# A change to a kernel

A Trainium2 kernel in raw Bass. Each change is traced through the code before it is run; then its result is given, and at the end why.

## The inputs

From the reference program:

~~~python
kernel_name = 'mk_xattn_ffn_d1_seqx_r2_6088c4'
~~~

The reference program's inputs, by name, type and shape:

~~~text
x: float32 [2, 2048, 512]
ctx_1024: float32 [2, 128, 512]
mask_Bx1xSxS2_fk0: float32 [2, 1, 2048, 128]
L0_xattn_wq_w: float32 [512, 512]
L0_xattn_wq_b: float32 [512]
L0_xattn_wk_w: float32 [512, 512]
L0_xattn_wk_b: float32 [512]
L0_xattn_wv_w: float32 [512, 512]
L0_xattn_wv_b: float32 [512]
L0_xattn_wo_w: float32 [512, 512]
L0_xattn_wo_b: float32 [512]
L0_ffn_w_freq_real: float32 [512, 512]
L0_ffn_w_freq_imag: float32 [512, 512]
L0_ffn_bias: float32 [512]
~~~

## The kernel

This version passes the check below. Parts that the changes do not touch are left out, as marked.

~~~python
from contextlib import ExitStack
import concourse.bass as bass
from concourse import mybir
ALU = mybir.AluOpType
ACT = mybir.ActivationFunctionType
AX = mybir.AxisListType
F32 = mybir.dt.float32
F32R = mybir.dt.float32r
F16 = mybir.dt.float16
D = 512
NB = 2
S = 2048
KEYS = 128
# ... lines 14 to 37 stand in the diff
        mid = {
            0: [("WO", c - 2, 0)],
            1: [("WO", c - 2, 1)],
            2: [("FF", c - 3, 0)],
# ... lines 42 to 48 stand in the diff
        lates = list(range(base + len(mid), len(fills)))
        items = []
        if 0 <= v - 2 < NS:
# ... lines 52 to 55 left out
        if 0 <= v - 3 < NS:
            items += [("PV", v - 3)]
        items += [("G", n) for n in lates]
        slots[v] = (items, held, mids)
# ... lines 60 to 75 stand in the diff
        def sem(name):
            return stack.enter_context(nc.semaphore(name))
        base = 16512
        top = nc.sbuf_usable_end
        stack.enter_context(nc.sbuf_tensor("arena", [128, (top - base) // 4 - 16], F32))
        pos = [base]
        def sb(name, shape, dt, where=None):
            n = 2 if dt == F16 else 4
            for s in shape[1:]:
                n *= s
            n = (n + 31) // 32 * 32
            a = pos[0] if where is None else where
            if where is None:
                pos[0] += n
# ... lines 90 to 154 stand in the diff
        A, PB, CX, G = bank[0:2], bank[2:4], bank[4], bank[5:8]
        d_x = [sem(f"d_x{i}") for i in range(NX)]
        d_m = [sem(f"d_m{i}") for i in range(NM)]
        d_q = [sem(f"d_q{i}") for i in range(2)]
# ... lines 159 to 182 stand in the diff
        x_d = x.rearrange("b (c t p) d -> p (b c) t d", t=2, p=128)
        m_d = mask.rearrange("b o (c t p) k -> p (b o c) t k", t=2, p=128)
        o_d = out.rearrange("b (n p) d -> p (b n) d", p=128)
        def w_view(w):
            return w.rearrange("(k p) n -> p k n", p=128)
        block = stack.enter_context(nc.Block())
        @block.sync
        def _(sp):
            def load_x(c):
# ... lines 192 to 222 stand in the diff
                    sp.dma_start_transpose(dst[:, t], src[:, t]).then_inc(d_t2[t], 16)
            def store(c, t):
                n = tile_of(c, t)
                sp.wait_ge(g_free, at["FF", c, t] + 1)
# ... lines 227 to 278 stand in the diff
            for i in range(NO):
                sp.wait_ge(d_o[i], 16 * len(range(i, 2 * NC, NO)))
        @block.tensor
        def _(pe):
            def split_mm(o, pairs):
                mm = []
                for (h, l), (m, n) in pairs:
                    mm += [(h, m), (h, n), (l, m)]
                for i, (a, b) in enumerate(mm):
                    last = pe.matmul(o, a, b, start=(i == 0), stop=(i == len(mm) - 1))
                return last
            def full_mm(o, pairs):
# ... lines 291 to 296 stand in the diff
                o = G[n % 3]
                if n >= 3:
                    pe.wait_ge(g_free, n - 2)
                if kind == "CT":
                    if c == 0:
                        pe.wait_ge(d_eye, 16)
                        pe.wait_ge(d_cx, 16)
                    for k in range(4):
# ... lines 305 to 315 stand in the diff
                elif kind == "U":
                    pe.wait_ge(p_l, 6 if c < 2 else 12)
                    pe.wait_ge(d_tb, 16)
                    u, dt = divmod(c, 2)
                    pairs = []
                    for part in range(2):
                        for k in range(2):
                            lhs = lp[:, 4 * (2 * u + part), 256 * k + 128 * dt:256 * k + 128 * dt + 128]
                            pairs.append((lhs, tb[:, 2 * part + k, :]))
                    last = full_mm(o[:], pairs)
                elif kind == "M":
                    pe.wait_ge(g_free, at["U", 3] + 1)
# ... lines 328 to 338 stand in the diff
                    pe.wait_ge(p_cl, 4 * c + 4)
                    g = slice(128 * f, 128 * f + 128)
                    last = split_mm(o[:], [((ch[:, c % 2, k, g], cl[:, c % 2, k, g]), (woh[:, k, :], wol[:, k, :]))
                                           for k in range(4)])
                elif kind == "FF":
                    pe.wait_ge(g_free, at["M", 3] + 1)
                    pe.wait_ge(d_t2[f], 32 * (c + 1))
                    last = split_mm(o[:], [((x1h[:, f, k, :], x1l[:, f, k, :]), (mh[:, k, :], ml[:, k, :]))
                                           for k in range(4)])
                last.then_inc(g_done, 1)
# ... lines 349 to 356 stand in the diff
                    pe.wait_ge(tt_done, n - 1)
                for j in range(4):
                    last = pe.matmul(A[n % 2][:, 128 * j:128 * j + 128], qs[c % 2][0:96, g, j, 128 * t:128 * t + 128],
                                     ks[0:96, g, j, c // (NC // NB), :], start=True, stop=True)
                last.then_inc(sc_done, 1)
            def turn(s, f):
# ... lines 363 to 366 left out
                for i in range(2):
                    for t in range(2):
                        a = 256 * i + 128 * t
                        last = pe.transpose(PB[f][:, a:a + 128], zs[:, s % NZ, t, 2 * f + i, :], ident[:])
                last.then_inc(pt_done, 1)
            def weigh(s):
                c, g = divmod(s, 4)
                b = c // (NC // NB)
                pe.wait_ge(pt_copied, 2 * s + 2)
# ... lines 376 to 382 stand in the diff
                                 rzb[:, s % 2, 4 * t:4 * t + 4, :], ident[:])
                for j in range(4):
                    h = 32 * (4 * g + j)
                    last = pe.matmul(CX[32 * j:32 * j + 32, 0:256], vs[:, b, h:h + 32],
                                     pt[:, s % 2, j, :], start=True, stop=True)
                last.then_inc(pv_done, 1)
            for v in range(V0, V1):
                for item in slots[v][0]:
# ... lines 391 to 394 left out
                    elif item[0] == "PT":
                        turn(*item[1:])
                    else:
# ... lines 398 to 407 stand in the diff
                if kind == "M":
# ... lines 409 to 437 stand in the diff
                for j in range(4):
                    z = zs[:, s % NZ, t, j, :]
                    i = 4 * t + j
                    last = act.activation(z, z, ACT.Exp, bias=nbias[:, s % 4, i:i + 1], scale=-NEG,
                                          accum_out=zsum[:, s % 4, i:i + 1])
                if t == 1:
                    last.then_inc(ex_done, 1)
            def copy_pt(s, f):
# ... lines 446 to 448 left out
                act.copy(pt[:, s % 2, 2 * f:2 * f + 2, :], PB[f][:]).then_inc(pt_copied, 1)
            def copy_rec(s):
                act.wait_ge(pv_done, s + 1)
                act.copy(rec[:, s % 2, :], CX[:, 256:512]).then_inc(rc_done, 1)
            def ctx_hi(s):
                c, g = divmod(s, 4)
                act.wait_ge(cn_done, s + 1)
                if g == 0 and c >= 2:
                    act.wait_ge(g_done, at["WO", c - 2, 1] + 1)
                act.copy(ch[:, c % 2, g, :], cn[:, s % 2, :]).then_inc(ch_done, 1)
            for v in range(V0, V1):
                c, r = divmod(v, 4)
                held, mids = slots[v][1:]
                if v == -9:
                    for i in range(2):
                        k = slice(2 * i, 2 * i + 2)
                        act.wait_ge(d_wq[i], 16)
                        act.activation(wqh[:, k], wqs[:, k], ACT.Identity, scale=SQ).then_inc(w_hi, 1)
                if v == 4:
                    act.wait_ge(d_wo, 16)
                    act.activation(woh[:], wos[:], ACT.Identity, scale=SO).then_inc(w_hi, 1)
# ... lines 470 to 482 left out
                if r == 1 and 0 <= c - 2 < NC:
                    norm_hi2(c - 2, 0)
# ... lines 485 to 492 stand in the diff
                kind, c, *rest = fills[n]
                f = rest[0] if rest else 0
# ... lines 495 to 500 stand in the diff
                    last = dve.tensor_copy(cxt[:, c], src[:].rearrange("p (k n) -> p k n", k=4))
                elif kind == "V":
# ... lines 503 to 522 stand in the diff
                    if n1 >= NO:
                        dve.wait_ge(d_o[n1 % NO], 16 * (n1 // NO))
                    last = dve.scalar_tensor_tensor(out=x1[:, n1 % NO, :], in0=src[:], scalar=1.0 / SO,
                                                    in1=xs[:, c % NX, f, :], op0=ALU.mult, op1=ALU.add)
# ... lines 527 to 533 stand in the diff
                n = 2 * s + t
                c = s // 4
                dve.wait_ge(sc_done, n + 1)
                dve.wait_ge(p_ms, c + 1)
                if t == 0 and s >= NZ:
                    dve.wait_ge(pt_done, 2 * (s - NZ) + 2)
                dve.tensor_tensor(zs[:, s % NZ, t], A[n % 2][:].rearrange("p (h k) -> p h k", h=4),
                                  ms[:, c % NM, t, :].unsqueeze(1).broadcast_to([128, 4, KEYS]),
                                  ALU.mult).then_inc(tt_done, 1)
            def zero_to_neg(s):
                z = zs[:, s % NZ].rearrange("p t h k -> p (t h k)")
                dve.wait_ge(tt_done, 2 * s + 2)
                dve.scalar_tensor_tensor(out=z, in0=z, scalar=0.0, in1=z, op0=ALU.is_equal,
                                         op1=ALU.subtract).then_inc(eq_done, 1)
# ... lines 548 to 554 left out
            def ctx_norm(s):
                dve.wait_ge(rc_done, s + 1)
# ... lines 557 to 572 stand in the diff
            def mean1(c, t):
                n = tile_of(c, t)
                dve.wait_ge(s1_done, n + 1)
                dve.bn_aggr(ag1[:, c % 2, t, :], st1[:, t, :]).then_inc(a1_done, 1)
            def stats2(c, t):
# ... lines 578 to 584 stand in the diff
                dve.wait_ge(s2_done, n + 1)
                dve.bn_aggr(ag2[:, t, :], st2[:, t, :]).then_inc(a2_done, 1)
            for v in range(V0, V1):
                c, r = divmod(v, 4)
                held, mids = slots[v][1:]
                if v == -9:
                    for i in range(2):
                        k = slice(2 * i, 2 * i + 2)
                        dve.wait_ge(w_hi, i + 1)
                        dve.scalar_tensor_tensor(out=wql[:, k], in0=wqs[:, k], scalar=SQ, in1=wqh[:, k],
                                                 op0=ALU.mult, op1=ALU.subtract).then_inc(w_lo, 1)
# ... lines 596 to 598 left out
                if 0 <= v < NS:
                    zero_to_neg(v)
                if 0 <= v - 4 < NS:
# ... lines 602 to 611 stand in the diff
                tasks += [(stats1, mean1, a, t) for a in range(NC) for t in range(2) if stats_slot(a, t) == v]
                if r == 0 and 0 <= c - 2 < NC:
                    tasks.append((stats2, mean2, c - 2, 0))
                if r == 1 and 0 <= c - 2 < NC:
# ... lines 616 to 622 left out
                if v in (6, 7):
                    k = slice(2 * (v - 6), 2 * (v - 6) + 2)
                    dve.wait_ge(w_hi, 3)
                    dve.scalar_tensor_tensor(out=wol[:, k], in0=wos[:, k], scalar=SO, in1=woh[:, k],
                                             op0=ALU.mult, op1=ALU.subtract).then_inc(w_lo, 1)
        @block.gpsimd
        def _(pool):
            small = [0]
            def step(ins):
# ... lines 632 to 677 stand in the diff
                    pool.wait_ge(ex_done, s - 3)
                pool.tensor_scalar(nbias[:, s % 4, :], nmin[:, s % 4, :], NEG, None, ALU.mult).then_inc(p_nb, 1)
            def spread(s):
# ... lines 681 to 683 left out
                pool.tensor_copy(rzb[:, s % 2], rz[:, s % 4, :].unsqueeze(2).broadcast_to([128, 8, 32])).then_inc(p_rz, 1)
            def ctx_lo(s):
                c, g = divmod(s, 4)
                pool.wait_ge(ch_done, s + 1)
                pool.tensor_tensor(cl[:, c % 2, g, :], cn[:, s % 2, :], ch[:, c % 2, g, :],
                                   ALU.subtract).then_inc(p_cl, 1)
            def fold(q):
                o1, o2 = ((ALU.add, ALU.add), (ALU.subtract, ALU.add),
                          (ALU.add, ALU.subtract), (ALU.subtract, ALU.subtract))[q]
                pool.wait_ge(d_lp[q], 16)
                for i, (a, b, o) in enumerate(((0, 1, o1), (2, 3, o1), (0, 2, o2))):
                    if i == 2:
# ... lines 696 to 733 stand in the diff
    n = D // 2
    k = np.arange(n)
    p, q = k, (D - k) % D
# ... lines 737 to 748 left out
    a[:, 0], b[:, 0], c[:, 0], d[:, 0] = wi[p, n], wi[q, n], z[0], z[0]
    a[0, 0], b[0, 0] = wr[n, n], z[0, 0]
# ... lines 751 to 756 stand in the diff
    kj = np.outer(np.arange(n), np.arange(D)) % D
    c, s = np.cos(2 * np.pi * kj / D), np.sin(2 * np.pi * kj / D)
# ... lines 759 to 762 left out
def kernel(x, ctx_1024, mask_Bx1xSxS2_fk0, L0_xattn_wq_w, L0_xattn_wq_b, L0_xattn_wk_w, L0_xattn_wk_b,
           L0_xattn_wv_w, L0_xattn_wv_b, L0_xattn_wo_w, L0_xattn_wo_b, L0_ffn_w_freq_real,
           L0_ffn_w_freq_imag, L0_ffn_bias):
    import numpy as np
    import concourse.bacc as bacc
# ... lines 768 to 781 stand in the diff
    args.append(nc.dram_tensor("out_0", (NB, S, D), F32, kind="ExternalOutput").ap())
    build(nc, *args)
    r = run_bass_kernel_spmd(nc, [arrays], core_ids=[0])
    return r.results[0]["out_0"]
~~~

## The check

Each version is built for the chip and then run in the instruction-level simulator with its race detector on. The run must end, and the outputs must be finite and agree with the reference within bounds. A version can fail by a data race, a semaphore race, a deadlock, NaN or inf, wrong values, a read of memory that it has not written, or a refusal by the build. The simulator fills memory that was never written with NaN and refuses most reads of bytes that still belong to an earlier tile.

## Change 1, to the kernel above

~~~diff
--- before.py
+++ after.py
@@ -14,24 +14,32 @@
 CH = 256
 NC = NB * S // CH
 NS = 4 * NC
-V0, V1 = -16, NS + 16
+V0, V1 = -11, NS + 16
 NEG = 1e9
 MASK_SCALE = 1e-9 / 32.0 ** 0.5 / 8.0
 EPS = 1e-5
 NX = 7
-NM = 3
+NM = 4
+NT = 2
 NZ = 3
-NO = 6
+NO = 8
 SQ = 8.0
 SO = 16.0
 def plan():
     fills, slots, held = [], {}, []
     early = {
-        -10: [("CT", 0), ("CT", 1)],
+        -10: [("CT", 0)],
         -9: [("K", 0)],
-        -8: [("K", 1)],
-        -4: [("V", 0)], -3: [("V", 1)],
-        -2: [("U", 0)], 0: [("U", 1)], 1: [("U", 2)], 2: [("U", 3)], 3: [("M", 0)], 4: [("M", 1)], 5: [("M", 2)], 7: [("M", 3)],
+        -8: [("W1", 0), ("ST", 0)],
+        -7: [("Q", 0, 0), ("Q", 0, 1)],
+        -6: [("Q", 0, 2), ("Q", 0, 3)],
+        -5: [("ST", 1), ("V", 0)],
+        -4: [("Q", 1, 0), ("Q", 1, 1)],
+        -3: [("Q", 1, 2), ("Q", 1, 3)],
+        -2: [("ST", 2)],
+        0: [("CT", 1), ("K", 1)], 1: [("V", 1)],
+        3: [("U", 0)], 4: [("U", 1)], 5: [("U", 2)], 6: [("U", 3)],
+        7: [("M", 0)], 9: [("M", 1)], 10: [("M", 2)], 11: [("M", 3)],
     }
     for v in range(V0, V1):
         c, r = divmod(v, 4)
@@ -42,7 +50,7 @@
             3: [("FF", c - 3, 1)],
         }[r]
         mid = [f for f in mid if 0 <= f[1] < NC] + early.get(v, [])
-        late = [f for f in [("Q", c + 2, r)] if 0 <= f[1] < NC]
+        late = [f for f in [("Q", c + 2, r)] if 2 <= f[1] < NC]
         base = len(fills)
         fills += mid + late
         mids = list(range(base, base + len(mid)))
@@ -60,16 +68,16 @@
         held = lates
     return fills, slots
 def stats_slot(c, t):
-    return (-15, -8, -5)[c] if c < 3 else 4 * (c - 4) + 1 + t
-def norm_slot(c):
-    return (-14, -7, -4)[c] if c < 3 else 4 * (c - 4) + 3
-def lo_slot(c, t):
-    return (-13, -6, -3)[c] if c < 3 else 4 * (c - 3) + t
+    return (-10, -7, -4)[c] if c < 3 else 4 * (c - 4) + 2 + t
+def small_slot(c):
+    return (-9, -6, -3)[c] if c < 3 else 4 * (c - 3)
+def hi_slot(c):
+    return (-9, -6, -3)[c] if c < 3 else 4 * (c - 3)
+def lo_slot(c):
+    return (-8, -5, -2)[c] if c < 3 else 4 * (c - 3) + 3
 def bo_slot(c, t):
-    return (-10, -2, -1)[c] + t if c < 3 else 4 * (c - 3) + 2 * t
-def turn_slot(c):
-    return (-12, -5, -2)[c] if c < 3 else 4 * (c - 3) + 2
-def build(nc, x, ctx_in, mask, wq, bq, wk, bk, wv, bv, wo, bo, lparts, tables, bf, eye, out):
+    return c + 1 if c < 3 else 4 * (c - 3) + 2 if t == 0 else 4 * (c - 2)
+def build(nc, x, xt, ctx_in, mask, wq, bq, wk, bk, wv, bv, wo, bo, lparts, tables, bf, eye, sel, out):
     fills, slots = plan()
     at = {f: n for n, f in enumerate(fills)}
     with ExitStack() as stack:
@@ -90,65 +98,71 @@
             assert a + n <= top, (name, a + n, top)
             return nc.alloc_sbuf_tensor_at(name, shape, dt, offset=a), a
         xs, _ = sb("xs", [128, NX, 2, D], F32)
-        xn, _ = sb("xn", [128, 2, D], F32)
-        xnh, _ = sb("xnh", [128, 2, D], F16)
-        xnl, _ = sb("xnl", [128, 2, D], F16)
-        xth, _ = sb("xth", [128, 2, 2, 4, 128], F16)
-        xtl, _ = sb("xtl", [128, 2, 2, 4, 128], F16)
+        xtr, _ = sb("xtr", [128, NT, 4, CH], F32)
+        xth, _ = sb("xth", [128, 2, 4, CH], F16)
+        xtl, _ = sb("xtl", [128, 2, 4, CH], F16)
+        srow, _ = sb("srow", [128, 2, CH], F16)
+        wz, _ = sb("wz", [128, D], F16)
+        stok, _ = sb("stok", [128, 2, 2, 128], F32)
         wqh, _ = sb("wqh", [128, 4, D], F16)
         wql, _ = sb("wql", [128, 4, D], F16)
         woh, _ = sb("woh", [128, 4, D], F16)
         wol, _ = sb("wol", [128, 4, D], F16)
-        mh, _ = sb("mh", [128, 4, D], F16)
-        ml, _ = sb("ml", [128, 4, D], F16)
         qh, _ = sb("qh", [128, 2, 4, CH], F16)
         ql, _ = sb("ql", [128, 2, 4, CH], F16)
         qs0, _ = sb("qs0", [128, 4, 4, CH], F16)
-        qs1, a_qs1 = sb("qs1", [128, 4, 4, CH], F16)
+        qs1, _ = sb("qs1", [128, 4, 4, CH], F16)
         qs = [qs0, qs1]
         ks, _ = sb("ks", [128, 4, 4, NB, KEYS], F16)
         vs, _ = sb("vs", [128, NB, D], F32)
         ident, _ = sb("ident", [128, 128], F32)
         ms, _ = sb("ms", [128, NM, 2, KEYS], F32)
-        zs, a_zs = sb("zs", [128, NZ, 2, 4, KEYS], F32)
+        zs, _ = sb("zs", [128, NZ, 2, 4, KEYS], F32)
         pt, a_pt = sb("pt", [128, 2, 4, CH], F32)
-        rec, _ = sb("rec", [128, 2, CH], F32)
+        rec, a_rec = sb("rec", [128, 2, CH], F32)
         rzb, _ = sb("rzb", [128, 2, 8, 32], F32)
-        cn, _ = sb("cn", [128, 2, CH], F32)
+        cn, a_cn = sb("cn", [128, 2, CH], F32)
         ch, a_ch = sb("ch", [128, 2, 4, CH], F16)
-        cl, _ = sb("cl", [128, 2, 4, CH], F16)
-        x1, _ = sb("x1", [128, NO, D], F32)
-        x1n, _ = sb("x1n", [128, 2, D], F32)
+        cl, a_cl = sb("cl", [128, 2, 4, CH], F16)
+        x1, a_x1 = sb("x1", [128, NO, D], F32)
         x1nh, _ = sb("x1nh", [128, 2, D], F16)
         x1nl, _ = sb("x1nl", [128, 2, D], F16)
         x1h, _ = sb("x1h", [128, 2, 4, 128], F16)
         x1l, _ = sb("x1l", [128, 2, 4, 128], F16)
-        assert pos[0] == a_ch + 32768
+        mh, _ = sb("mh", [128, 4, D], F16)
+        ml, _ = sb("ml", [128, 4, D], F16)
+        assert pos[0] == a_x1 + 32768
         tb, _ = sb("tb", [128, 4, D], F32)
         bob, _ = sb("bob", [128, D], F32)
         bfb, _ = sb("bfb", [128, D], F32)
-        bqc, _ = sb("bqc", [128, 4], F32)
+        selt, _ = sb("selt", [128, 2, 128], F32)
         bkc, _ = sb("bkc", [128, 4], F32)
-        half, _ = sb("half", [128, 2], F32)
+        half, _ = sb("half", [128, 2, 2], F32)
         st1, _ = sb("st1", [128, 2, 6], F32)
         ag1, _ = sb("ag1", [128, 2, 2, 2], F32)
-        sm1, _ = sb("sm1", [128, 2, 3, 2], F32)
+        ve1, _ = sb("ve1", [128, 2], F32)
+        rs1, _ = sb("rs1", [128, 4, 2], F32)
+        h16, _ = sb("h16", [128, 2, 2], F16)
         st2, _ = sb("st2", [128, 2, 6], F32)
         ag2, _ = sb("ag2", [128, 2, 2], F32)
-        sm2, _ = sb("sm2", [128, 2, 4], F32)
+        ve2, _ = sb("ve2", [128, 2], F32)
+        rs2, _ = sb("rs2", [128, NO], F32)
+        stu, _ = sb("stu", [128, 6], F32)
+        agu, _ = sb("agu", [128, 2], F32)
         nmin, _ = sb("nmin", [128, 4, 8], F32)
         nbias, _ = sb("nbias", [128, 4, 8], F32)
         zsum, _ = sb("zsum", [128, 4, 8], F32)
         rz, _ = sb("rz", [128, 4, 8], F32)
         us, a_us = sb("us", [128, 4, D], F32)
         wvs, a_wv = sb("wvs", [128, 4, D], F32)
-        wks, _ = sb("wks", [128, 4, D], F32, a_zs)
-        cxs, _ = sb("cxs", [128, NB, D], F32, a_zs + 8192)
-        bvb, _ = sb("bvb", [128, D], F32, a_pt + 4096)
-        cxt, _ = sb("cxt", [128, NB, 4, KEYS], F32, a_pt)
-        kh, _ = sb("kh", [128, 4, NB, KEYS], F16, a_qs1)
-        kl, _ = sb("kl", [128, 4, NB, KEYS], F16, a_qs1 + 2048)
-        lp, _ = sb("lp", [128, 16, 512], F32, a_ch)
+        wks, _ = sb("wks", [128, 4, D], F32, a_pt)
+        cxs, _ = sb("cxs", [128, NB, D], F32, a_ch)
+        cxt, _ = sb("cxt", [128, NB, 4, KEYS], F32, a_cl)
+        bvb, _ = sb("bvb", [128, D], F32, a_cn)
+        bqb, _ = sb("bqb", [128, D], F32, a_rec)
+        kh, _ = sb("kh", [128, 4, NB, KEYS], F16)
+        kl, _ = sb("kl", [128, 4, NB, KEYS], F16)
+        lp, _ = sb("lp", [128, 16, 512], F32, a_x1)
         wqs, _ = sb("wqs", [128, 4, D], F32, a_us)
         wos, _ = sb("wos", [128, 4, D], F32, a_wv)
         bank = [stack.enter_context(nc.psum_tensor(f"bank{i}", [128, 512], F32)) for i in range(8)]
@@ -159,24 +173,25 @@
         d_o = [sem(f"d_o{i}") for i in range(NO)]
         d_eye, d_cx, d_wk, d_wv, d_wo, d_bb = (sem(f"d_{n}") for n in ("eye", "cx", "wk", "wv", "wo", "bb"))
         d_wq = [sem(f"d_wq{i}") for i in range(2)]
-        d_b, d_bv, d_tb, d_ks = (sem(f"d_{n}") for n in ("b", "bv", "tb", "ks"))
+        d_b, d_bv, d_tb, d_sel = (sem(f"d_{n}") for n in ("b", "bv", "tb", "sel"))
+        d_ks = [sem(f"d_ks{i}") for i in range(NB)]
+        d_xt = [sem(f"d_xt{i}") for i in range(NT)]
         d_lp = [sem(f"d_lp{i}") for i in range(4)]
-        d_t1 = [sem(f"d_t1{i}") for i in range(2)]
         d_t2 = [sem(f"d_t2{i}") for i in range(2)]
         g_done, sc_done, pt_done, pv_done = (sem(n) for n in ("g_done", "sc_done", "pt_done", "pv_done"))
         g_hi, ex_done, pt_copied, ch_done = (sem(n) for n in ("g_hi", "ex_done", "pt_copied", "ch_done"))
         w_hi, rc_done = sem("w_hi"), sem("rc_done")
-        h1_done, h2_done = sem("h1_done"), sem("h2_done")
+        h1_done, h2_done, st_done, wz_hi = (sem(n) for n in ("h1_done", "h2_done", "st_done", "wz_hi"))
         g_free, tt_done, eq_done, mn_done = (sem(n) for n in ("g_free", "tt_done", "eq_done", "mn_done"))
         rz_done, cn_done, s1_done, a1_done, s2_done, a2_done, w_lo = (
             sem(n) for n in ("rz_done", "cn_done", "s1_done", "a1_done", "s2_done", "a2_done", "w_lo"))
-        l2_done = sem("l2_done")
-        p_l1 = sem("p_l1")
-        p_const, p_ms, p_nb, p_cl, p_n1, p_xb, p_n2, p_x1b, p_sm, p_l, p_rz = (
-            sem(n) for n in ("p_const", "p_ms", "p_nb", "p_cl", "p_n1", "p_xb", "p_n2", "p_x1b", "p_sm", "p_l", "p_rz"))
+        u_done, wz_lo = sem("u_done"), sem("wz_lo")
+        p_l1, p_l2, p_zero = (sem(n) for n in ("p_l1", "p_l2", "p_zero"))
+        p_const, p_ms, p_nb, p_cl, p_st, p_xb, p_r2, p_x1b, p_sm, p_l, p_rz = (
+            sem(n) for n in ("p_const", "p_ms", "p_nb", "p_cl", "p_st", "p_xb", "p_r2", "p_x1b", "p_sm", "p_l", "p_rz"))
         hi_count = {}
         for n, f in enumerate(fills):
-            if f[0] in ("Q", "M", "K"):
+            if f[0] in ("Q", "M", "K", "W1"):
                 hi_count[n] = len(hi_count) + 1
         def tile_of(c, t):
             return 2 * c + t
@@ -192,31 +207,25 @@
                 if c >= NX:
                     sp.wait_ge(g_free, at["WO", c - NX, 1] + 1)
                 sp.dma_start(xs[:, c % NX], x_d[:, c]).then_inc(d_x[c % NX], 16)
+            def load_xt(c):
+                if c >= NT:
+                    sp.wait_ge(p_l1, c - NT + 1)
+                sp.dma_start(xtr[:, c % NT], xt[:, c]).then_inc(d_xt[c % NT], 16)
             def load_mask(c):
                 if c >= NM:
                     sp.wait_ge(tt_done, 2 * (4 * (c - NM) + 3) + 2)
                 sp.dma_start(ms[:, c % NM], m_d[:, c]).then_inc(d_m[c % NM], 16)
             def stack_q(c):
                 sp.wait_ge(g_free, at["Q", c, 3] + 1)
-                if c == 1:
-                    sp.wait_ge(d_ks, 12 * 16)
                 if c >= 2:
                     sp.wait_ge(sc_done, 2 * (4 * (c - 2) + 3) + 2)
                 for j in range(4):
                     for k, src in enumerate((qh, ql, qh)):
                         sp.dma_start(qs[c % 2][32 * k:32 * k + 32, :, j, :],
                                      src[32 * j:32 * j + 32, c % 2, :, :]).then_inc(d_q[c % 2], 16)
-            def turn_xn(c):
-                sp.wait_ge(h1_done, c + 1)
-                sp.wait_ge(p_l1, 2 * c + 2)
-                if c >= 2:
-                    sp.wait_ge(g_done, at["Q", c - 2, 3] + 1)
-                for src, dst in ((xnh, xth), (xnl, xtl)):
-                    sp.dma_start_transpose(dst[:, c % 2].rearrange("p t k n -> p (t k) n"),
-                                           src[:].rearrange("p t d -> p (t d)")).then_inc(d_t1[c % 2], 16)
             def turn_x1n(c, t):
                 n = tile_of(c, t)
-                sp.wait_ge(l2_done, n + 1)
+                sp.wait_ge(p_l2, n + 1)
                 if c >= 1:
                     sp.wait_ge(g_done, at["FF", c - 1, t] + 1)
                 for src, dst in ((x1nh, x1h), (x1nl, x1l)):
@@ -227,52 +236,66 @@
                 sp.dma_start(o_d[:, n], x1[:, n % NO, :]).then_inc(d_o[n % NO], 16)
             def load_parts(i):
                 sp.dma_start(lp[:, 4 * i:4 * i + 4, :], lparts[:, 4 * i:4 * i + 4, :]).then_inc(d_lp[i], 16)
+            def stack_k(b):
+                sp.wait_ge(g_free, at["K", b] + 1)
+                for j in range(4):
+                    for k, src in enumerate((kh, kh, kl)):
+                        sp.dma_start(ks[32 * k:32 * k + 32, :, j, b, :],
+                                     src[32 * j:32 * j + 32, :, b, :]).then_inc(d_ks[b], 16)
+            def row(v):
+                return v.rearrange("(o n) -> o n", o=1).broadcast_to([128, D])
             sp.dma_start(cxs[:], ctx_in.rearrange("b k d -> k b d")).then_inc(d_cx, 16)
             sp.dma_start(ident[:], eye).then_inc(d_eye, 16)
             sp.dma_start(wks[:], w_view(wk)).then_inc(d_wk, 16)
-            load_x(0)
-            sp.dma_start(bqc[:], bq).then_inc(d_b, 16)
             sp.dma_start(bkc[:], bk).then_inc(d_b, 16)
             for i in range(2):
                 sp.dma_start(wqs[:, 2 * i:2 * i + 2], w_view(wq)[:, 2 * i:2 * i + 2]).then_inc(d_wq[i], 16)
+            load_x(0)
+            load_xt(0)
+            sp.dma_start(selt[:], sel).then_inc(d_sel, 16)
+            sp.dma_start(bqb[:], row(bq)).then_inc(d_sel, 16)
             load_x(1)
-            sp.dma_start(bvb[:], bv.rearrange("(o n) -> o n", o=1).broadcast_to([128, D])).then_inc(d_bv, 16)
-            sp.dma_start(bob[:], bo.rearrange("(o n) -> o n", o=1).broadcast_to([128, D])).then_inc(d_bb, 16)
-            sp.dma_start(bfb[:], bf.rearrange("(o n) -> o n", o=1).broadcast_to([128, D])).then_inc(d_bb, 16)
+            load_xt(1)
             sp.dma_start(wvs[:], w_view(wv)).then_inc(d_wv, 16)
+            sp.dma_start(bvb[:], row(bv)).then_inc(d_bv, 16)
             load_mask(0)
             load_x(2)
-            load_parts(0)
-            load_parts(1)
-            sp.dma_start(tb[:], tables).then_inc(d_tb, 16)
-            load_parts(2)
-            turn_xn(0)
-            sp.wait_ge(g_free, at["K", 1] + 1)
-            for j in range(4):
-                for k, src in enumerate((kh, kh, kl)):
-                    sp.dma_start(ks[32 * k:32 * k + 32, :, j, :, :].rearrange("p g b k -> p g (b k)"),
-                                 src[32 * j:32 * j + 32].rearrange("p g b k -> p g (b k)")).then_inc(d_ks, 16)
+            load_mask(1)
+            stack_k(0)
+            load_xt(2)
+            sp.dma_start(bob[:], row(bo)).then_inc(d_bb, 16)
+            sp.dma_start(bfb[:], row(bf)).then_inc(d_bb, 16)
             for v in range(V0, V1):
                 c, r = divmod(v, 4)
+                if v == -5:
+                    stack_q(0)
+                    sp.dma_start(tb[:], tables).then_inc(d_tb, 16)
+                    for i in range(2):
+                        load_parts(i)
+                if v == -2:
+                    stack_q(1)
+                    for i in range(2, 4):
+                        load_parts(i)
+                    for i in range(3, 5):
+                        load_x(i)
+                if v == 1:
+                    stack_k(1)
+                if v == 2:
+                    sp.wait_ge(g_done, at["V", 1] + 1)
+                    sp.dma_start(wos[:], w_view(wo)).then_inc(d_wo, 16)
                 if r == 0 and 0 <= c - 3 < NC:
                     turn_x1n(c - 3, 1)
-                if r == 0 and 1 <= c + 1 < NC:
-                    load_mask(c + 1)
+                if r == 0 and 2 <= c + 2 < NC:
+                    load_mask(c + 2)
                 if r == 0 and 0 <= c - 4 < NC:
                     store(c - 4, 1)
-                if r == 1 and 0 <= c + 1 < NC:
+                if r == 0 and 3 <= c + 4 < NC:
+                    load_xt(c + 4)
+                if r == 1 and 2 <= c + 1 < NC:
                     stack_q(c + 1)
-                for a in range(1, NC):
-                    if turn_slot(a) == v:
-                        turn_xn(a)
-                if v == 0:
-                    sp.wait_ge(g_done, at["V", 1] + 1)
-                    sp.dma_start(wos[:], w_view(wo)).then_inc(d_wo, 16)
-                if v == -3:
-                    load_parts(3)
                 if r == 3 and 0 <= c - 2 < NC:
                     turn_x1n(c - 2, 0)
-                if r == 3 and 3 <= c + 5 < NC:
+                if r == 3 and 5 <= c + 5 < NC:
                     load_x(c + 5)
                 if r == 3 and 0 <= c - 3 < NC:
                     store(c - 3, 0)
@@ -291,6 +314,11 @@
                 for i, (a, b) in enumerate(pairs):
                     last = pe.matmul(o, a, b, start=(i == 0), stop=(i == len(pairs) - 1))
                 return last
+            def stat_rows(o, c):
+                pe.wait_ge(p_st, c + 1)
+                for t in range(2):
+                    last = pe.transpose(o[:, 256 + 128 * t:384 + 128 * t], stok[:, c % 2, t], ident[:])
+                return last
             def fill(n):
                 kind, c, *rest = fills[n]
                 f = rest[0] if rest else 0
@@ -305,11 +333,17 @@
                         last = pe.transpose(o[:, 128 * k:128 * k + 128], cxs[:, c, 128 * k:128 * k + 128], ident[:])
                 elif kind == "K":
                     pe.wait_ge(d_wk, 16)
-                    pe.wait_ge(g_free, at["CT", 1] + 1)
+                    pe.wait_ge(g_free, at["CT", c] + 1)
+                    for g in range(4):
+                        last = full_mm(o[:, 128 * g:128 * g + 128],
+                                       [(wks[:, k, 128 * g:128 * g + 128], cxt[:, c, k, :]) for k in range(4)])
+                elif kind == "W1":
+                    pe.wait_ge(d_sel, 2 * 16)
                     for i in range(2):
-                        g = 2 * c + i
-                        last = full_mm(o[:, 256 * i:256 * i + 256],
-                                       [(wks[:, k, 128 * g:128 * g + 128], cxt[:, :, k, :]) for k in range(4)])
+                        pe.wait_ge(d_wq[i], 16)
+                    last = full_mm(o[:], [(selt[:, 0], wqs[:, k, :]) for k in range(4)] + [(selt[:, 1], bqb[:])])
+                elif kind == "ST":
+                    last = stat_rows(o, c)
                 elif kind == "V":
                     pe.wait_ge(d_wv, 16)
                     last = full_mm(o[:], [(cxt[:, c, k, :], wvs[:, k, :]) for k in range(4)])
@@ -328,11 +362,17 @@
                     last = full_mm(o[:], [(us[:, k, 128 * c:128 * c + 128], tb[:, k, :]) for k in range(4)])
                 elif kind == "Q":
                     pe.wait_ge(w_lo, 2)
-                    pe.wait_ge(d_t1[c % 2], 32 * (c // 2 + 1))
+                    pe.wait_ge(wz_lo, 1)
+                    pe.wait_ge(p_l1, c + 1)
+                    pe.wait_ge(st_done, c + 1)
                     g = slice(128 * f, 128 * f + 128)
-                    last = split_mm(o[:, 0:256].rearrange("p (t n) -> p t n", t=2),
-                                    [((wqh[:, k, g], wql[:, k, g]), (xth[:, c % 2, :, k, :], xtl[:, c % 2, :, k, :]))
-                                     for k in range(4)])
+                    mm = []
+                    for k in range(4):
+                        mm += [(wqh[:, k, g], xth[:, c % 2, k]), (wql[:, k, g], xth[:, c % 2, k]),
+                               (wqh[:, k, g], xtl[:, c % 2, k])]
+                    last = full_mm(o[:, 0:256], mm + [(wz[:, g], srow[:, c % 2])])
+                    if f == 2 and 3 <= c + 1 < NC:
+                        last = stat_rows(o, c + 1)
                 elif kind == "WO":
                     pe.wait_ge(w_lo, 4)
                     pe.wait_ge(ch_done, 4 * c + 4)
@@ -349,8 +389,8 @@
             def scores(s, t):
                 n = 2 * s + t
                 c, g = divmod(s, 4)
-                if s == 0:
-                    pe.wait_ge(d_ks, 12 * 16)
+                if g == 0 and c % (NC // NB) == 0:
+                    pe.wait_ge(d_ks[c // (NC // NB)], 12 * 16)
                 if g == 0:
                     pe.wait_ge(d_q[c % 2], 12 * 16 * (c // 2 + 1))
                 if n >= 2:
@@ -376,7 +416,7 @@
                 if s >= 1:
                     pe.wait_ge(cn_done, s)
                 else:
-                    pe.wait_ge(g_free, at["V", 1] + 1)
+                    pe.wait_ge(g_free, at["V", 0] + 1)
                 pe.wait_ge(p_rz, s + 1)
                 for t in range(2):
                     pe.transpose(CX[:, 256 + 128 * t:384 + 128 * t],
@@ -398,10 +438,17 @@
                         weigh(item[1])
         @block.scalar
         def _(act):
+            def stat_copy(src, c):
+                if c == 0:
+                    act.wait_ge(p_zero, 2)
+                return act.copy(srow[0:64, c % 2], src[0:64, 256:512])
             def hi(n):
+                kind, c, *rest = fills[n]
+                if kind == "ST":
+                    act.wait_ge(g_done, n + 1)
+                    stat_copy(G[n % 3], c).then_inc(st_done, 1)
                 if n not in hi_count:
                     return
-                kind, c, *rest = fills[n]
                 f = rest[0] if rest else 0
                 src = G[n % 3]
                 act.wait_ge(g_done, n + 1)
@@ -409,29 +456,30 @@
                     last = act.activation(mh[:, c, :], src[:], ACT.Identity, scale=SO)
                 elif kind == "K":
                     if c == 0:
-                        act.wait_ge(d_b, 2 * 16)
-                    for i in range(2):
-                        g = 2 * c + i
-                        last = act.activation(kh[:, g], src[:, 256 * i:256 * i + 256].rearrange(
-                            "p (b k) -> p b k", b=NB), ACT.Identity, bias=bkc[:, g:g + 1])
+                        act.wait_ge(d_b, 16)
+                    for g in range(4):
+                        last = act.activation(kh[:, g, c], src[:, 128 * g:128 * g + 128], ACT.Identity,
+                                              bias=bkc[:, g:g + 1])
+                elif kind == "W1":
+                    last = act.activation(wz[:], src[:], ACT.Identity, scale=SQ)
                 elif kind == "Q":
-                    if c == 0:
-                        act.wait_ge(p_const, 2)
+                    if f == 2 and 3 <= c + 1 < NC:
+                        stat_copy(src, c + 1).then_inc(st_done, 1)
                     if f == 0 and c >= 2:
                         act.wait_ge(d_q[c % 2], 12 * 16 * (c // 2))
-                    last = act.activation(qh[:, c % 2, f, :], src[:, 0:256], ACT.Identity, bias=bqc[:, f:f + 1])
+                    last = act.copy(qh[:, c % 2, f, :], src[:, 0:256])
                 last.then_inc(g_hi, 1)
-            def norm_hi1(c):
-                act.wait_ge(p_n1, 2 * c + 2)
-                if c >= 1:
-                    act.wait_ge(d_t1[(c - 1) % 2], 32 * ((c - 1) // 2 + 1))
-                act.copy(xnh[:], xn[:]).then_inc(h1_done, 1)
+            def split_hi(c):
+                act.wait_ge(d_xt[c % NT], 16 * (c // NT + 1))
+                if c >= 2:
+                    act.wait_ge(g_done, at["Q", c - 2, 3] + 1)
+                act.copy(xth[:, c % 2], xtr[:, c % NT]).then_inc(h1_done, 1)
             def norm_hi2(c, t):
                 n = tile_of(c, t)
-                act.wait_ge(p_n2, n + 1)
+                act.wait_ge(g_free, at["WO", c, t] + 1)
                 if c >= 1:
                     act.wait_ge(d_t2[t], 32 * c)
-                act.copy(x1nh[:, t], x1n[:, t]).then_inc(h2_done, 1)
+                act.copy(x1nh[:, t], x1[:, n % NO, :]).then_inc(h2_done, 1)
             def exps(s, t):
                 if t == 0:
                     act.wait_ge(p_nb, s + 1)
@@ -485,8 +533,8 @@
                 if r == 2 and 0 <= c - 2 < NC:
                     norm_hi2(c - 2, 1)
                 for a in range(NC):
-                    if norm_slot(a) == v:
-                        norm_hi1(a)
+                    if hi_slot(a) == v:
+                        split_hi(a)
         @block.vector
         def _(dve):
             def lo(n):
@@ -495,6 +543,8 @@
                 src = G[n % 3]
                 if n in hi_count:
                     dve.wait_ge(g_hi, hi_count[n])
+                elif kind == "ST":
+                    dve.wait_ge(st_done, c + 1)
                 else:
                     dve.wait_ge(g_done, n + 1)
                 if kind == "CT":
@@ -503,20 +553,31 @@
                     dve.wait_ge(d_bv, 16)
                     last = dve.tensor_tensor(vs[:, c, :], src[:], bvb[:], ALU.add)
                 elif kind == "U":
-                    last = dve.tensor_scalar(us[:, c, :], src[:], 1.0 / D, None, ALU.mult)
+                    dve.bn_stats(stu[:], src[:]).then_inc(u_done, 1)
+                    dve.wait_ge(u_done, 2 * c + 1)
+                    dve.bn_aggr(agu[:], stu[:]).then_inc(u_done, 1)
+                    dve.wait_ge(u_done, 2 * c + 2)
+                    last = dve.tensor_scalar(us[:, c, :], src[:], agu[:, 0:1], 1.0 / D, ALU.subtract, ALU.mult)
                 elif kind == "M":
                     last = dve.scalar_tensor_tensor(out=ml[:, c, :], in0=src[:], scalar=SO, in1=mh[:, c, :],
                                                     op0=ALU.mult, op1=ALU.subtract)
                 elif kind == "K":
-                    for i in range(2):
-                        g = 2 * c + i
+                    for g in range(4):
                         last = dve.scalar_tensor_tensor(
-                            out=kl[:, g], in0=src[:, 256 * i:256 * i + 256].rearrange("p (b k) -> p b k", b=NB),
-                            scalar=bkc[:, g:g + 1], in1=kh[:, g], op0=ALU.add, op1=ALU.subtract)
+                            out=kl[:, g, c], in0=src[:, 128 * g:128 * g + 128], scalar=bkc[:, g:g + 1],
+                            in1=kh[:, g, c], op0=ALU.add, op1=ALU.subtract)
+                elif kind == "W1":
+                    last = dve.scalar_tensor_tensor(out=wz[32:64], in0=src[32:64], scalar=SQ, in1=wz[32:64],
+                                                    op0=ALU.mult, op1=ALU.subtract)
+                    last.then_inc(wz_lo, 1)
+                    dve.wait_ge(wz_lo, 1)
+                    dve.engine_nop().then_inc(g_free, 1)
+                    return
+                elif kind == "ST":
+                    dve.engine_nop().then_inc(g_free, 1)
+                    return
                 elif kind == "Q":
-                    last = dve.scalar_tensor_tensor(
-                        out=ql[:, c % 2, f, :], in0=src[:, 0:256], scalar=bqc[:, f:f + 1],
-                        in1=qh[:, c % 2, f, :], op0=ALU.add, op1=ALU.subtract)
+                    last = dve.tensor_tensor(ql[:, c % 2, f, :], src[:, 0:256], qh[:, c % 2, f, :], ALU.subtract)
                 elif kind == "WO":
                     n1 = tile_of(c, f)
                     dve.wait_ge(p_xb, n1 + 1)
@@ -527,7 +588,7 @@
                 elif kind == "FF":
                     n1 = tile_of(c, f)
                     dve.wait_ge(p_x1b, n1 + 1)
-                    last = dve.scalar_tensor_tensor(out=x1[:, n1 % NO, :], in0=src[:], scalar=1.0 / SO,
+                    last = dve.scalar_tensor_tensor(out=x1[:, n1 % NO, :], in0=src[:], scalar=rs2[:, n1 % NO:n1 % NO + 1],
                                                     in1=x1[:, n1 % NO, :], op0=ALU.mult, op1=ALU.add)
                 last.then_inc(g_free, 1)
             def mask_mul(s, t):
@@ -557,16 +618,12 @@
                 if s >= 2:
                     dve.wait_ge(p_cl, s - 1)
                 dve.tensor_tensor(cn[:, s % 2, :], CX[:, 0:256], rec[:, s % 2, :], ALU.mult).then_inc(cn_done, 1)
-            def norm_lo2(c, t):
-                n = tile_of(c, t)
-                dve.wait_ge(h2_done, n + 1)
-                dve.tensor_tensor(x1nl[:, t], x1n[:, t], x1nh[:, t], ALU.subtract).then_inc(l2_done, 1)
             def stats1(c, t):
                 n = tile_of(c, t)
                 if t == 0:
                     dve.wait_ge(d_x[c % NX], 16 * (c // NX + 1))
                     if c >= 2:
-                        dve.wait_ge(p_n1, 2 * (c - 2) + 2)
+                        dve.wait_ge(p_st, c - 1)
                 if n >= 2:
                     dve.wait_ge(a1_done, n - 1)
                 dve.bn_stats(st1[:, t, :], xs[:, c % NX, t, :]).then_inc(s1_done, 1)
@@ -578,7 +635,7 @@
                 n = tile_of(c, t)
                 dve.wait_ge(g_free, at["WO", c, t] + 1)
                 if n >= 2:
-                    dve.wait_ge(p_n2, n - 1)
+                    dve.wait_ge(p_r2, n - 1)
                 dve.bn_stats(st2[:, t, :], x1[:, n % NO, :]).then_inc(s2_done, 1)
             def mean2(c, t):
                 n = tile_of(c, t)
@@ -602,10 +659,6 @@
                     ctx_norm(v - 4)
                 if 0 <= v < NS:
                     least(v)
-                if r == 2 and 0 <= c - 2 < NC:
-                    norm_lo2(c - 2, 0)
-                if r == 3 and 0 <= c - 2 < NC:
-                    norm_lo2(c - 2, 1)
                 for n in held + mids:
                     lo(n)
                 tasks = []
@@ -632,46 +685,54 @@
                 small[0] += 1
                 ins.then_inc(p_sm, 1)
                 pool.wait_ge(p_sm, small[0])
-            def norm1(c):
+            def stat_cols(c):
                 pool.wait_ge(a1_done, 2 * c + 2)
-                a, m = ag1[:, c % 2], sm1[:, c % 2]
-                step(pool.tensor_scalar(m[:, 0, :], a[:, :, 1], EPS, None, ALU.add))
-                step(pool.tensor_tensor(m[:, 1, :], m[:, 0, :], half[:], ALU.pow))
-                step(pool.tensor_scalar(m[:, 2, :], a[:, :, 0], -1.0, None, ALU.mult))
-                if c >= 1:
-                    pool.wait_ge(h1_done, c)
-                    pool.wait_ge(p_l1, 2 * c)
-                for t in range(2):
-                    pool.tensor_scalar(xn[:, t, :], xs[:, c % NX, t, :], m[:, 2, t:t + 1], m[:, 1, t:t + 1],
-                                       ALU.add, ALU.mult).then_inc(p_n1, 1)
-            def norm_lo1(c, t):
+                a = ag1[:, c % 2]
+                step(pool.tensor_scalar(ve1[:], a[:, :, 1], EPS, None, ALU.add))
+                if c >= 4:
+                    pool.wait_ge(p_ms, c - 3)
+                pool.tensor_tensor(rs1[:, c % 4], ve1[:], half[:, 0], ALU.pow)
+                step(pool.tensor_tensor(a[:, :, 1], ve1[:], half[:, 1], ALU.pow))
+                step(pool.tensor_copy(h16[:], a))
+                if c >= 2:
+                    pool.wait_ge(st_done, c - 1)
+                z = stok[:, c % 2, :, 0:64].rearrange("p t (u w) -> p t u w", u=2)[:, :, :, 0:2]
+                step(pool.tensor_copy(z, h16[:].unsqueeze(2).broadcast_to([128, 2, 2, 2])))
+                pool.tensor_tensor(stok[:, c % 2, :, 2:4], a, h16[:], ALU.subtract).then_inc(p_st, 1)
+            def split_lo(c):
                 pool.wait_ge(h1_done, c + 1)
-                if c >= 1 and t == 0:
-                    pool.wait_ge(d_t1[(c - 1) % 2], 32 * ((c - 1) // 2 + 1))
-                pool.tensor_tensor(xnl[:, t], xn[:, t], xnh[:, t], ALU.subtract).then_inc(p_l1, 1)
+                pool.tensor_tensor(xtl[:, c % 2], xtr[:, c % NT], xth[:, c % 2], ALU.subtract).then_inc(p_l1, 1)
             def add_bo(c, t):
                 if c == 0 and t == 0:
                     pool.wait_ge(d_bb, 2 * 16)
-                pool.wait_ge(p_n1, 2 * c + t + 1)
+                pool.wait_ge(a1_done, 2 * c + t + 1)
                 z = xs[:, c % NX, t, :]
                 pool.tensor_tensor(z, z, bob[:], ALU.add).then_inc(p_xb, 1)
-            def norm2(c, t):
+            def rstd2(c, t):
                 n = tile_of(c, t)
                 pool.wait_ge(a2_done, n + 1)
-                m = sm2[:, t]
-                step(pool.tensor_scalar(m[:, 0:1], ag2[:, t, 1:2], EPS, None, ALU.add))
-                step(pool.tensor_tensor(m[:, 1:2], m[:, 0:1], half[:, 0:1], ALU.pow))
-                step(pool.tensor_scalar(m[:, 2:3], ag2[:, t, 0:1], -1.0, None, ALU.mult))
-                if n >= 2:
-                    pool.wait_ge(l2_done, n - 1)
+                step(pool.tensor_scalar(ve2[:, t:t + 1], ag2[:, t, 1:2], EPS, SO * SO, ALU.add, ALU.mult))
+                if n >= NO:
+                    pool.wait_ge(g_free, at["FF", (n - NO) // 2, t] + 1)
+                pool.tensor_tensor(rs2[:, n % NO:n % NO + 1], ve2[:, t:t + 1], half[:, 0, 0:1], ALU.pow).then_inc(p_r2, 1)
+            def norm_lo2(c, t):
+                n = tile_of(c, t)
+                pool.wait_ge(h2_done, n + 1)
+                pool.tensor_tensor(x1nl[:, t], x1[:, n % NO, :], x1nh[:, t], ALU.subtract).then_inc(p_l2, 1)
+            def add_bf(c, t):
+                n = tile_of(c, t)
+                pool.wait_ge(s2_done, n + 1)
+                pool.wait_ge(p_l2, n + 1)
+                pool.wait_ge(p_r2, n + 1)
                 z = x1[:, n % NO, :]
-                pool.tensor_scalar(x1n[:, t, :], z, m[:, 2:3], m[:, 1:2], ALU.add, ALU.mult).then_inc(p_n2, 1)
-                pool.wait_ge(p_n2, n + 1)
                 pool.tensor_tensor(z, z, bfb[:], ALU.add).then_inc(p_x1b, 1)
             def scale_mask(c):
                 pool.wait_ge(d_m[c % NM], 16 * (c // NM + 1))
-                z = ms[:, c % NM]
-                pool.tensor_scalar(z, z, MASK_SCALE, None, ALU.mult).then_inc(p_ms, 1)
+                pool.wait_ge(p_st, c + 1)
+                for t in range(2):
+                    z = ms[:, c % NM, t]
+                    last = pool.tensor_scalar(z, z, rs1[:, c % 4, t:t + 1], MASK_SCALE, ALU.mult, ALU.mult)
+                last.then_inc(p_ms, 1)
             def bias(s):
                 pool.wait_ge(mn_done, s + 1)
                 if s >= 4:
@@ -696,38 +757,48 @@
                         pool.wait_ge(p_l, 3 * q + 2)
                     a, b = 4 * q + a, 4 * q + b
                     pool.tensor_tensor(lp[:, a, :], lp[:, a, :], lp[:, b, :], o).then_inc(p_l, 1)
-            pool.memset(half[:], -0.5).then_inc(p_const, 1)
-            pool.wait_ge(p_const, 1)
-            pool.wait_ge(d_b, 2 * 16)
-            pool.tensor_scalar(bqc[:], bqc[:], SQ, None, ALU.mult).then_inc(p_const, 1)
+            pool.memset(half[:, 0], -0.5).then_inc(p_const, 1)
+            pool.memset(half[:, 1], 0.5).then_inc(p_const, 1)
+            pool.memset(stok[:], 0.0).then_inc(p_zero, 1)
+            pool.memset(srow[:], 0.0).then_inc(p_zero, 1)
+            pool.wait_ge(p_const, 2)
+            pool.wait_ge(p_zero, 2)
             for v in range(V0, V1):
                 c, r = divmod(v, 4)
                 if 0 <= v - 3 < NS:
                     spread(v - 3)
+                for a in range(3):
+                    if lo_slot(a) == v:
+                        split_lo(a)
+                for a in range(NC):
+                    if small_slot(a) == v:
+                        stat_cols(a)
+                if r == 1 and 0 <= c - 3 < NC:
+                    add_bf(c - 3, 0)
+                    add_bf(c - 3, 1)
                 if r == 1 and 0 <= c - 2 < NC:
-                    norm2(c - 2, 0)
+                    rstd2(c - 2, 0)
                 if r == 2 and 0 <= c - 2 < NC:
-                    norm2(c - 2, 1)
-                for a in range(NC):
-                    if norm_slot(a) == v:
-                        norm1(a)
-                for a in range(NC):
-                    if bo_slot(a, 0) == v:
-                        add_bo(a, 0)
+                    rstd2(c - 2, 1)
+                    norm_lo2(c - 2, 0)
+                if r == 3 and 0 <= c - 2 < NC:
+                    norm_lo2(c - 2, 1)
+                if v == -4:
+                    scale_mask(0)
+                if 0 <= v < NS:
+                    bias(v)
                 if 0 <= v - 4 < NS:
                     ctx_lo(v - 4)
-                if 0 <= v < NS:
-                    bias(v)
                 for a in range(NC):
                     for t in range(2):
-                        if lo_slot(a, t) == v:
-                            norm_lo1(a, t)
-                if r == 0 and 0 <= c + 1 < NC:
+                        if bo_slot(a, t) == v:
+                            add_bo(a, t)
+                if r == 0 and 1 <= c + 1 < NC:
                     scale_mask(c + 1)
-                for a in range(NC):
-                    if bo_slot(a, 1) == v:
-                        add_bo(a, 1)
-                for q in {-6: [0], -5: [1], -3: [2], -2: [3]}.get(v, []):
+                for a in range(3, NC):
+                    if lo_slot(a) == v:
+                        split_lo(a)
+                for q in {-1: [0, 1], 0: [2], 1: [3]}.get(v, []):
                     fold(q)
 def host_layout(wr, wi):
     import numpy as np
@@ -751,6 +822,12 @@
     l4 = [a, b, c, d]
     parts = np.stack([m.reshape(2, 128, n).transpose(1, 0, 2).reshape(128, 2 * n) for m in l1 + l2 + l3 + l4], 1)
     return np.ascontiguousarray(parts)
+def select_rows():
+    import numpy as np
+    z = np.zeros((128, 2, 128), np.float32)
+    z[:, 0, [0, 2, 32]] = -1.0
+    z[0, 1, [1, 3, 33]] = 1.0
+    return z
 def dft_tables():
     import numpy as np
     n = D // 2
@@ -768,14 +845,14 @@
     from concourse.bass_utils import run_bass_kernel_spmd
     nc = bacc.Bacc("TRN2", target_bir_lowering=False, num_devices=1)
     arrays = {
-        "in_x": x, "in_ctx": ctx_1024, "in_mask": mask_Bx1xSxS2_fk0,
+        "in_x": x, "in_xt": np.asarray(x).reshape(NC, CH, 4, 128).transpose(3, 0, 2, 1), "in_ctx": ctx_1024, "in_mask": mask_Bx1xSxS2_fk0,
         "in_wq": L0_xattn_wq_w, "in_bq": L0_xattn_wq_b, "in_wk": L0_xattn_wk_w, "in_bk": L0_xattn_wk_b,
         "in_wv": L0_xattn_wv_w, "in_bv": L0_xattn_wv_b, "in_wo": L0_xattn_wo_w, "in_bo": L0_xattn_wo_b,
         "in_lparts": host_layout(np.asarray(L0_ffn_w_freq_real), np.asarray(L0_ffn_w_freq_imag)),
         "in_tables": dft_tables(), "in_bf": L0_ffn_bias, "in_eye": np.eye(128, dtype=np.float32),
+        "in_sel": select_rows(),
     }
-    for n in ("in_bq", "in_bk"):
-        arrays[n] = np.asarray(arrays[n]).reshape(4, 128).T
+    arrays["in_bk"] = np.asarray(arrays["in_bk"]).reshape(4, 128).T
     arrays = {n: np.ascontiguousarray(a) for n, a in arrays.items()}
     args = [nc.dram_tensor(n, a.shape, mybir.dt.from_np(a.dtype), kind="ExternalInput").ap()
             for n, a in arrays.items()]
~~~

### Trace

**Step 1. Hunks in order.**
- Constants and `plan()`: V0 -11, NM 4, NT 2, NO 8. New fills W1 and ST. Q(0) and Q(1) move into `early`; CT1, K1 and V1 move to v=0 and v=1; U to 3-6; M to 7, 9, 10, 11.
- Slot functions: new `small_slot` and `hi_slot`; `lo_slot` and `bo_slot` change.
- Allocation: xtr, srow, wz, stok, selt, bqb, rs1, rs2, h16, stu and agu are new; wks, cxs, cxt, bvb and lp move; kh and kl get their own bytes.
- Semaphores: d_xt, d_ks[b], d_sel, st_done, wz_lo, u_done, p_st, p_l2, p_r2, p_zero.
- SP: `load_xt`, `stack_k(b)`; `turn_xn` is gone.
- PE: `stat_rows`, W1, ST, K per batch, Q with a stat row.
- ACT: `stat_copy`, `split_hi`, `norm_hi2` from x1.
- DVE: U centred, nops for W1 and ST, FF scaled by rs2.
- Pool: `stat_cols`, `split_lo`, `rstd2`, `norm_lo2`, `add_bf`, mask scaled by rs1.
- Host: in_xt and in_sel.

**Step 2. Does the SBUF sum fit?** xs through stok is 28672+8192+4096+4096+1024+1024+2048 = 49152. The four wq/wo halves reach 65536, qh/ql 73728, qs 90112, ks 98304, vs 102400, ident 102912, ms 107008, zs 119296, pt 127488, rec/rzb/cn 133632, ch/cl 141824. The x1 group is 16384+4*2048+2*4096 = 32768, which meets the assert, giving 174592. tb, bob, bfb and selt reach 187904; the small tensors 188896; us and wvs 205280; kh and kl 209376. Adding 16512 gives 225888. The SBUF page of the Trainium skill gives 224 KiB active, 229376, so 3488 bytes remain if `sbuf_usable_end` is that end.

**Step 3. Are the overlays dead before reuse?** wks lies on pt and is last read by K1 (v=0); `copy_pt(0)` follows the PT transposes, issued later on PE, whose matmuls complete in program order. cxs on ch and cxt on cl are last read by CT1, K1 and V1 (v≤1); ch and cl are first written after pv_done from `weigh(0)`. bqb on rec ends with W1. bvb on cn is read by DVE at v=1, and DVE writes cn at v=4. lp on x1..ml is last read by U3 (v=6); M waits `at["U", 3] + 1`, and WO(0,0) first writes x1 at v=8. us over wqs: U0 follows W1 and both wql operations. All are ordered.

**Step 4. Algebra of the stat rows.** stok columns 0, 1, 32, 33 hold the hi parts of mean and std; 2, 3 hold the lo parts. selt puts -colsum(wq) in rows 0, 2, 32 and bq in rows 1, 3, 33. ACT writes wz with scale SQ, and DVE turns rows 32:64 into the residual. The product is hi·hi + lo·hi + hi·lo, so Q holds SQ*((x-mean)W + std*b). The missing rstd arrives through `rs1[:, c % 4, t:t + 1]` in the mask, and the zero test is unaffected. srow rows 64-127 are cleared by the Pool memset, and `p_zero` 2 orders that before ACT. No unwritten row is read.

**Step 5. Stat ring.** ST0, ST1 and ST2 give st_done 1, 2, 3. Q(2,2) at v=2 carries stats 3 and waits p_st 4, from `stat_cols(3)` at v=0, fed by stats1 at -2 and -1. `stat_copy(3)` writes srow[1], last read by Q(1,3), an earlier fill. Q(3,0) at v=4 waits st_done 4. A middle trip, Q(8,2) at v=26, takes `stat_cols(9)` from v=24. The last is Q(14,2) with stats 15; Q(15,2) adds none. stok slot reuse waits st_done c-1; ag1 reuse waits p_st c-1. rs1 slot reuse waits p_ms c-3, already counted by Pool itself.

**Step 6. xt ring.** `load_xt(3)` at v=-4 waits p_l1 2 (`split_lo(1)`, v=-5). `split_hi(3)` at v=0 waits d_xt[1] 32 and g_done of Q(1,3). `split_lo(3)` at v=3 lets Q(3,0) run at v=4, and `load_xt(5)` at v=4 waits p_l1 4. No cycle, and one load at a time is in flight per semaphore.

**Step 7. p_xb order.** Slots give (0,0),(0,1) at 1; (1,0),(1,1),(3,0) at 2; (2,0),(2,1) at 3; (3,1) at 4. WO(2,0) waits p_xb 5, which (3,0) meets before (2,0) is added. Is that read unordered? WO(2,0) is at v=16, and DVE passed `p_ms` 4 at v=12, incremented by Pool at v=8, after the v=3 addition. The data are ordered by that wait.

**Step 8. FFN side.** Row i of us runs over the input dimension on its free axis, so subtracting `agu[:, 0:1]` makes M's input-column sums zero, and raw x1 needs no mean. rs2 = ((var+eps)*SO²)^-0.5 = rstd/SO, matching mh's SO. u_done waits 2c+1 and 2c+2 order bn_stats, bn_aggr and use. x1nh reuse waits d_t2; x1nl follows h2_done. `add_bf` waits s2_done, p_l2 and p_r2, so statistics and both splits have read x1 first. FF reads rs2 after p_x1b. x1 with NO=8: tile n waits `d_o` 16*(n//8); the final count is 64 each.

**Step 9. PSUM banks.** `stat_rows` uses columns 256:512 of Q's own bank after Q's group is complete, so a start flag harms nothing. K's four groups are sequential. ACT reads first, and DVE waits g_hi or st_done, so no bank has two engines. W1's g_free follows wz_lo.

**Step 10. Slots at v≥0.** K1 at v=0 waits `g_free, at["CT", 1] + 1`, which DVE gives in `lo(CT1)` of the same slot, after `zero_to_neg(0)` and `least(0)`, which need scores(0). If PE issued the mids before scores(0), the two would deadlock. The order stands in the left-out lines 52-55, so it is not decided here. At v=9, M1 waits for WO(0,0) and late Q(4,1) for Q(4,0): both fine. M0 at 7 waits for U3 from slot 6.

**Step 11. Masks, heads and arguments.** load_mask(4) at v=8 waits tt_done 8; scale_mask(c+1) at v=4c precedes its use. ks batch 1 is stacked at v=1 and awaited at c=8. V0's value is awaited by weigh(0). The array order matches the parameters of `build`, and in_xt is [128, 16, 4, 256].

**Step 12. Weighing.** No race or wrong value is found. The open items are the same-slot wait of K1, decided by unseen lines, and the 3488-byte margin. The riskiest new access is Q's read of srow and wz, closed by `pe.wait_ge(st_done, c + 1)` and `pe.wait_ge(wz_lo, 1)`. The forecast is a pass, with deadlock as the main alternative.

Verdict before the run: it passes the check (chance of passing: 75 in 100).

### Result

The version passed the check. It also gave the right result on a Trainium2 chip.

## Why change 1 passed

A near version deadlocked:

~~~text
DeadlockException: Deadlock detected!
simulate(): machine quiescent with 50 timeline(s) still parked — deadlock:
  core 0 I-153: parked on SemWait { wait: SyncWait { sync_type: semaphore, id: 157, ant_name: Some("g_free"), wait_mode: sem_ge_imm, wait_value: Some(8), wait_reg: None }, receive_overhead_ns: 0 }
  core 0 I-5019: parked on SemWait { wait: SyncWait { sync_type: semaphore, id: 143, ant_name: Some("g_done"), wait_mode: sem_ge_imm, wait_value: Some(5), wait_reg: None }, receive_overhead_ns: 8 }
[cut]
~~~

From that version to this one:

~~~diff
--- before.py
+++ after.py
@@ -192,5 +192,5 @@
         hi_count = {}
         for n, f in enumerate(fills):
-            if f[0] in ("Q", "M", "K", "ST", "W1"):
+            if f[0] in ("Q", "M", "K", "W1"):
                 hi_count[n] = len(hi_count) + 1
         def tile_of(c, t):
@@ -444,7 +444,10 @@
                 return act.copy(srow[0:64, c % 2], src[0:64, 256:512])
             def hi(n):
+                kind, c, *rest = fills[n]
+                if kind == "ST":
+                    act.wait_ge(g_done, n + 1)
+                    stat_copy(G[n % 3], c).then_inc(st_done, 1)
                 if n not in hi_count:
                     return
-                kind, c, *rest = fills[n]
                 f = rest[0] if rest else 0
                 src = G[n % 3]
@@ -460,6 +463,4 @@
                 elif kind == "W1":
                     last = act.activation(wz[:], src[:], ACT.Identity, scale=SQ)
-                elif kind == "ST":
-                    last = stat_copy(src, c)
                 elif kind == "Q":
                     if f == 2 and 3 <= c + 1 < NC:
@@ -543,4 +544,6 @@
                 if n in hi_count:
                     dve.wait_ge(g_hi, hi_count[n])
+                elif kind == "ST":
+                    dve.wait_ge(st_done, c + 1)
                 else:
                     dve.wait_ge(g_done, n + 1)
~~~

`Q` is where this could most easily have stopped. Its first matmul follows `pe.wait_ge(st_done, c + 1)`, so `Q(0, 0)` needs st_done 1. For c = 0, 1, 2 the only source is the `ST` fill, in `stat_copy(G[n % 3], c).then_inc(st_done, 1)`. From c = 3 it is the copy inside `Q(c - 1, 2)`.

The near version kept "ST" in `hi_count` and ran `last = stat_copy(src, c)`, which fell through to `last.then_inc(g_hi, 1)`. The copy ran, but st_done stayed 0.

The fills are CT0, K0, W1, ST0, then Q(0,0) to Q(0,3), numbered 0 to 7. ACT in `hi` for Q(0,0) waits g_done 5, as the message prints. `stack_q(0)` on SP waits `at["Q", c, 3] + 1` = 8 on g_free, also as printed. Of the waits before the first matmul of `Q(0, 0)`, the two versions differ only in what reaches st_done, so PE is parked on st_done 1; the printed part of the message does not show that line.

The rule comes from the code: a wait needs an increment of that same semaphore. With "ST" out of `hi_count`, the DVE takes `dve.wait_ge(st_done, c + 1)` before its nop frees the bank, so that slot is still released after ACT's read.

The trace in hindsight. Steps 5 and 9 decided it: "ST0, ST1 and ST2 give st_done 1, 2, 3" names the increments that the near version lacked, and the DVE wait on st_done is noted. Step 12 names the same wait as the riskiest access, though it quotes only the wait and not the increment. The SBUF sum recounts to 225888, leaving 3488 of 229376 bytes, and the build accepted it. Step 10 rested on left-out lines; the pass settles that the K1 and scores(0) order does not deadlock. The trace named no fault that the passing version has.

To carry over. When a fill kind gets its own completion semaphore, check that each kind's branch increments the semaphore its consumer waits for, and that it does not fall through to a shared increment of another one.
